# A change to a kernel

A Trainium2 kernel in raw Bass. Each change is traced through the code before it is run; then its result is given, and at the end why.

## The inputs

From the reference program:

~~~python
kernel_name = 'mk_xattn_seq_d1_seqx_r2_e184a8'
~~~

The reference program's inputs, by name, type and shape:

~~~text
x: float32 [2, 2048, 640]
ctx_2048: float32 [2, 154, 1024]
L0_xattn_Wq: float32 [640, 640]
L0_xattn_Wk: float32 [640, 1024]
L0_xattn_Wv: float32 [640, 1024]
L0_xattn_Wk_ip: float32 [640, 1024]
L0_xattn_Wv_ip: float32 [640, 1024]
L0_xattn_Wo: float32 [640, 640]
L0_xattn_bo: float32 [640]
~~~

## The kernel

This version passes the check below.

~~~python
from contextlib import ExitStack
import numpy as np
import concourse.bass as bass
from concourse import mybir
ACT = mybir.ActivationFunctionType
ALU = mybir.AluOpType
AXIS = mybir.AxisListType
F32 = mybir.dt.float32
F32R = mybir.dt.float32r
P = 128
BATCHES, SEQ, C, CTX_C = 2, 2048, 640, 1024
HEADS, KEYS, BRANCHES = 20, 77, 2
D = C // HEADS
SCALE = float(np.float32(1.0) / np.sqrt(np.float32(D)))
GROUP = P // D
GROUPS = C // P
CTX_CHUNKS = CTX_C // P
N = 256
SUB = N // P
TILES = BATCHES * SEQ // N
STEPS = TILES // BATCHES
UNITS = TILES * GROUPS
BLK = BRANCHES * KEYS
SHIFT_ROW = 3 * D
STACK = SHIFT_ROW + BRANCHES
PASSES = 3
STEPS_OF_PRODUCT = PASSES * GROUPS
MAX_ITEMS = GROUP + 1
SPREAD_LAG = 5
OUT_LAG = 10
HALF = D // 2
WARM_UP = 7
PIECES = [(0, 1), (1, 2), (2, 4), (4, 6), (6, 8)]
DMA = 16
class Unit:
    def __init__(self, t, c):
        carry, c = divmod(c, GROUPS * BATCHES)
        self.t, self.c = t + carry, c
        self.batch, self.g = divmod(c, GROUPS)
        self.slot = c % 2
        self.fixed = isinstance(self.t, int)
    def plus(self, k):
        return Unit(self.t, self.c + k)
    def tile_plus(self, k):
        return Unit(self.t, self.c - self.g + k * GROUPS)
    def number(self, scale=1, plus=0):
        return self.t * (GROUPS * BATCHES * scale) + (self.c * scale + plus)
    def tile(self, scale=1, plus=0):
        return self.t * (BATCHES * scale) + (self.batch * scale + plus)
    def uses_of_slot(self, scale=1):
        return self.t * (GROUPS * BATCHES // 2 * scale) + (self.c // 2 + 1) * scale
    def exists(self):
        return not self.fixed or 0 <= self.t < STEPS
def wait(eng, sem, value):
    if not isinstance(value, int) or value > 0:
        eng.wait_ge(sem, value)
def build(nc, x_d, ctx_d, wq_d, wk_d, wv_d, wo_d, bo_d, out_d):
    with ExitStack() as stack:
        def sbuf(name, shape, dt=F32, scope=stack):
            return scope.enter_context(nc.sbuf_tensor(name, shape, dt))
        def psum(name):
            return stack.enter_context(nc.psum_tensor(name, [P, 512], F32))
        def sem(name):
            return stack.enter_context(nc.semaphore(name))
        wq_hi = sbuf("wq_hi", [P, GROUPS, C], F32R)
        wo_hi = sbuf("wo_hi", [P, GROUPS, C], F32R)
        with ExitStack() as raw:
            wq_raw = sbuf("wq_raw", [P, GROUPS, C], scope=raw)
            wo_raw = sbuf("wo_raw", [P, GROUPS, C], scope=raw)
        wq_lo = sbuf("wq_lo", [P, GROUPS, C], F32R)
        wo_lo = sbuf("wo_lo", [P, GROUPS, C], F32R)
        k_stack = sbuf("k_stack", [P, BRANCHES, HEADS, BATCHES, KEYS], F32R)
        k_heads = sbuf("k_heads", [P, GROUPS, BATCHES, BRANCHES, KEYS], F32R)
        v = sbuf("v", [P, BRANCHES, BATCHES, C])
        bo = sbuf("bo", [P, GROUPS])
        ident = sbuf("ident", [P, P])
        sum_first = sbuf("sum_first", [P, D])
        sum_one = sbuf("sum_one", [P, 2 * D])
        low_rows = sbuf("low_rows", [P, 1])
        spread = sbuf("spread", [P, GROUPS, GROUP, D], F32R)
        x_raw = sbuf("x_raw", [P, GROUPS, N])
        x_hi = sbuf("x_hi", [P, BATCHES, GROUPS, N], F32R)
        x_lo = sbuf("x_lo", [P, BATCHES, GROUPS, N], F32R)
        q_hi = sbuf("q_hi", [P, 2, N], F32R)
        q_stack = sbuf("q_stack", [P, 2, GROUP, N], F32R)
        row_max = sbuf("row_max", [P, 2, BRANCHES, GROUP, SUB])
        max_rows = sbuf("max_rows", [BRANCHES * SUB * GROUP, 2, P], F32R)
        with ExitStack() as before:
            stage = [sbuf(f"stage{i}", [P, CTX_CHUNKS * C], scope=before) for i in range(BRANCHES)]
            ctx = sbuf("ctx", [P, BRANCHES, CTX_CHUNKS, BATCHES, KEYS], scope=before)
        probs = sbuf("probs", [P, GROUP, BRANCHES * N])
        scaled = sbuf("scaled", [P, 2, BRANCHES * N])
        attn_hi = sbuf("attn_hi", [P, BATCHES, GROUPS, N], F32R)
        pv_sb = sbuf("pv_sb", [P, GROUPS, BRANCHES * N])
        attn_lo = sbuf("attn_lo", [P, BATCHES, GROUPS, N], F32R)
        res = sbuf("res", [P, GROUPS, N])
        inv = sbuf("inv", [P, BRANCHES * N])
        inv_parts = sbuf("inv_parts", [P, BRANCHES * N], F32R)
        y = sbuf("y", [P, 2, N])
        v_chan = [stage[0][:, (GROUP + 2) * BRANCHES * N + br * GROUPS * BATCHES * KEYS:][:, 0:GROUPS * BATCHES * KEYS]
                  .rearrange("p (g n) -> p g n", g=GROUPS) for br in range(BRANCHES)]
        q_ps = psum("q_ps")
        x_ps = psum("x_ps")
        a_ps = [psum("a_ps0"), psum("a_ps1")]
        b_ps = [psum("b_ps0"), psum("b_ps1")]
        pv_ps = psum("pv_ps")
        sum_ps = psum("sum_ps")
        x_loaded = sem("x_loaded")
        wq_loaded, wo_loaded = sem("wq_loaded"), sem("wo_loaded")
        bo_loaded = sem("bo_loaded")
        ctx_loaded = [[sem(f"ctx_loaded{br}_{n}") for n in range(len(PIECES))] for br in range(BRANCHES)]
        wk_loaded = [[sem(f"wk_loaded{br}_{n}") for n in range(len(PIECES))] for br in range(BRANCHES)]
        wv_loaded = [[sem(f"wv_loaded{br}_{n}") for n in range(len(PIECES))] for br in range(BRANCHES)]
        wq_hi_done, wq_lo_done = sem("wq_hi_done"), sem("wq_lo_done")
        wo_hi_done, wo_lo_done = sem("wo_hi_done"), sem("wo_lo_done")
        consts = sem("consts")
        low_rows_done = sem("low_rows_done")
        shift_done = sem("shift_done")
        rows_picked = sem("rows_picked")
        k_acc = sem("k_acc")
        k_hi_done = sem("k_hi_done")
        k_lo_done = sem("k_lo_done")
        k_copied = [sem(f"k_copied{n}") for n in range(2)]
        v_acc = sem("v_acc")
        v_kept = [sem(f"v_kept{n}") for n in range(2)]
        v_turned = sem("v_turned")
        v_done = [sem(f"v_done{n}") for n in range(2)]
        v_zeroed = sem("v_zeroed")
        probs_zeroed = sem("probs_zeroed")
        x_hi_done, x_lo_done = sem("x_hi_done"), sem("x_lo_done")
        q_acc = sem("q_acc")
        q_hi_done = sem("q_hi_done")
        q_top_done = sem("q_top_done")
        q_low_done = sem("q_low_done")
        q_third = [sem(f"q_third{s}") for s in range(2)]
        max_ready, max_turned_over = sem("max_ready"), sem("max_turned_over")
        first_max_ready = sem("first_max_ready")
        max_read = sem("max_read")
        max_in = [sem(f"max_in{s}") for s in range(2)]
        b_ready, b_drained = sem("b_ready"), sem("b_drained")
        pv_ready = sem("pv_ready")
        pv_drained = sem("pv_drained")
        inv_done = sem("inv_done")
        sums_ready = sem("sums_ready")
        inv_spread = sem("inv_spread")
        out_ready = sem("out_ready")
        scaled_done = sem("scaled_done")
        y_done = sem("y_done")
        y_added = sem("y_added")
        last_added = sem("last_added")
        attn_done = sem("attn_done")
        attn_hi_done, attn_lo_done = sem("attn_hi_done"), sem("attn_lo_done")
        res_loaded = [sem(f"res_loaded{m}") for m in range(GROUPS)]
        stored = sem("stored")
        INV_STEPS = BRANCHES + 2
        K_ITEMS = BRANCHES * GROUPS
        max_banks = [*b_ps, *a_ps]
        k_banks = [a_ps, b_ps]
        v_banks = [[pv_ps, sum_ps], b_ps]
        turn_banks = [x_ps, pv_ps, sum_ps]
        def group_cols(g):
            return slice(g // 2 * BATCHES * KEYS, (g // 2 + 1) * BATCHES * KEYS)
        LAST = Unit(STEPS - 1, GROUPS)
        last_out = [x_ps, pv_ps, x_ps, pv_ps, x_ps, *a_ps, *b_ps, q_ps]
        LAST_CHUNKS = [LAST.plus(m) for m in range(-GROUPS, GROUPS)]
        def last_place(c):
            return x_raw[:, c.g, :] if c.number() >= LAST.number() else res[:, c.g, :]
        block = stack.enter_context(nc.Block())
        def stages(emit):
            def pair(t):
                for c in range(GROUPS * BATCHES):
                    emit(Unit(t, c))
            pair(0)
            with emit.engine.Fori(1, STEPS - 1) as t:
                pair(t)
            pair(STEPS - 1)
        @block.sync
        def _(sp):
            def pieces(weights, br, loaded, parts=range(len(PIECES)), with_ctx=False):
                w = stage[br][:].rearrange("p (k c) -> p k c", k=CTX_CHUNKS)
                for n in parts:
                    first, end = PIECES[n]
                    if with_ctx:
                        sp.dma_start(ctx[:, br, first:end], ctx_d[:, br, first:end]).then_inc(ctx_loaded[br][n], DMA)
                    sp.dma_start(w[:, first:end], weights[br, :, first:end]).then_inc(loaded[br][n], DMA)
            pieces(wk_d, 0, wk_loaded, with_ctx=True)
            pieces(wk_d, 1, wk_loaded, with_ctx=True)
            sp.wait_ge(k_acc, 1)
            pieces(wv_d, 0, wv_loaded, range(3))
            sp.dma_start(wq_raw[:], wq_d).then_inc(wq_loaded, DMA)
            pieces(wv_d, 0, wv_loaded, range(3, 4))
            sp.dma_start(x_raw[:], x_d[0, 0]).then_inc(x_loaded, DMA)
            pieces(wv_d, 0, wv_loaded, range(4, len(PIECES)))
            sp.dma_start(bo[:], bo_d).then_inc(bo_loaded, DMA)
            sp.wait_ge(k_acc, 2)
            pieces(wv_d, 1, wv_loaded)
            sp.dma_start(wo_raw[:], wo_d).then_inc(wo_loaded, DMA)
            sp.wait_ge(x_lo_done, 1)
            sp.dma_start(x_raw[:], x_d[0, 1]).then_inc(x_loaded, DMA)
            def maxima(u):
                wait(sp, max_read, u.number(MAX_ITEMS, MAX_ITEMS))
                sp.dma_start(q_stack[SHIFT_ROW:STACK, u.slot].bitcast(F32),
                             max_rows[:, u.slot, :].bitcast(F32)).then_inc(max_in[u.slot], DMA)
            def store(c):
                wait(sp, y_added, c.number(1, 1))
                sp.dma_start(out_d[c.t, c.batch, :, c.g, :], res[:, c.g, :]).then_inc(stored, DMA)
            def load_residual(c):
                wait(sp, stored, c.number(DMA, (1 - GROUPS) * DMA))
                if c.fixed and c.number() == 0:
                    sp.wait_ge(v_acc, BRANCHES)
                sp.dma_start(res[:, c.g, :], x_d[c.t, c.batch, :, c.g, :]).then_inc(res_loaded[c.g], DMA)
            def third_block(u):
                wait(sp, q_top_done, u.number(1, 1))
                sp.dma_start(q_stack[2 * D:3 * D, u.slot].bitcast(F32),
                             q_stack[0:D, u.slot].bitcast(F32)).then_inc(q_third[u.slot], DMA)
            def emit(u):
                ahead = u.tile_plus(2)
                if u.plus(1).exists():
                    maxima(u.plus(1))
                if u.plus(2).exists():
                    third_block(u.plus(2))
                if u.plus(-OUT_LAG).exists():
                    store(u.plus(-OUT_LAG))
                if u.plus(GROUPS - OUT_LAG).exists():
                    load_residual(u.plus(GROUPS - OUT_LAG))
                if u.g == 2 and ahead.exists():
                    wait(sp, x_lo_done, u.tile(1, 2))
                    sp.dma_start(x_raw[:], x_d[ahead.t, ahead.batch]).then_inc(x_loaded, DMA)
            third_block(Unit(0, 0))
            maxima(Unit(0, 0))
            third_block(Unit(0, 1))
            emit.engine = sp
            stages(emit)
            for n, c in enumerate(LAST_CHUNKS):
                sp.wait_ge(last_added, n + 1)
                sp.dma_start(out_d[c.t, c.batch, :, c.g, :], last_place(c)).then_inc(stored, DMA)
            sp.wait_ge(stored, TILES * GROUPS * DMA)
        @block.gpsimd
        def _(pool):
            nc.gpsimd.memset(ident[:], 0.0).then_inc(consts, 1)
            pool.wait_ge(consts, 1)
            nc.gpsimd.affine_select(out=ident[:], in_=ident[:], compare_op=ALU.not_equal, fill=1.0, base=0,
                                    pattern=[[-1, P]], channel_multiplier=1).then_inc(consts, 1)
            nc.gpsimd.memset(sum_one[:], 0.0).then_inc(consts, 1)
            nc.gpsimd.memset(sum_first[:], 1.0).then_inc(consts, 1)
            pool.wait_ge(consts, 4)
            nc.gpsimd.memset(sum_one[:, D - 1:2 * D:HALF], 1.0).then_inc(consts, 1)
            for c in (0, HALF):
                nc.gpsimd.memset(sum_first[:, c + 1:c + GROUPS], 0.0).then_inc(consts, 1)
            nc.gpsimd.memset(spread[:].bitcast(F32), 0.0).then_inc(consts, 1)
            for step, row in enumerate((0, HALF)):
                pool.wait_ge(consts, 8 + step)
                nc.gpsimd.affine_select(out=spread[:], in_=spread[:], compare_op=ALU.not_equal, fill=1.0, base=-row,
                                        pattern=[[-1, GROUPS], [-D, GROUP], [0, D]],
                                        channel_multiplier=1).then_inc(consts, 1)
            def split_x(u):
                wait(pool, x_hi_done, u.tile(1, 1))
                nc.gpsimd.tensor_tensor(x_lo[:, u.batch], x_raw[:], x_hi[:, u.batch].bitcast(F32),
                                        ALU.subtract).then_inc(x_lo_done, 1)
            def add_branches(u):
                wait(pool, scaled_done, u.number(1, 1))
                s = u.slot
                nc.gpsimd.tensor_tensor(scaled[:, s, 0:N], scaled[:, s, 0:N], scaled[:, s, N:2 * N],
                                        ALU.add).then_inc(attn_done, 1)
            def attn_low(u):
                wait(pool, attn_hi_done, u.number(1, 1))
                nc.gpsimd.tensor_tensor(attn_lo[:, u.batch, u.g, :], scaled[:, u.slot, 0:N],
                                        attn_hi[:, u.batch, u.g, :].bitcast(F32), ALU.subtract).then_inc(attn_lo_done, 1)
            def add_residual(c):
                wait(pool, y_done, c.number(1, 1))
                wait(pool, res_loaded[c.g], c.tile(DMA, DMA))
                nc.gpsimd.tensor_tensor(res[:, c.g, :], y[:, c.slot, :], res[:, c.g, :], ALU.add).then_inc(y_added, 1)
            def emit(u):
                ahead, norm, chunk = u.tile_plus(1), u.plus(-SPREAD_LAG), u.plus(-OUT_LAG)
                if norm.plus(-1).exists():
                    if u.g == 1:
                        add_branches(norm.plus(-1))
                    attn_low(norm.plus(-1))
                if norm.exists() and u.g != 0:
                    add_branches(norm)
                if u.g == 1 and ahead.exists() and not (u.fixed and u.number() == 1):
                    split_x(ahead)
                if chunk.exists():
                    add_residual(chunk)
            split_x(Unit(0, 0))
            split_x(Unit(0, GROUPS))
            emit.engine = pool
            stages(emit)
            attn_low(LAST.plus(-1))
            add_branches(LAST)
            for g in range(GROUPS):
                if g + 1 < GROUPS:
                    add_branches(LAST.plus(g + 1))
                attn_low(LAST.plus(g))
        @block.scalar
        def _(act):
            def q_high(u):
                wait(act, q_acc, u.number(1, 1))
                wait(act, max_ready, u.number(1, -1))
                wait(act, q_low_done, u.number(1, -1))
                nc.scalar.activation(q_hi[:, u.slot, :], q_ps[:, 0:N], ACT.Copy).then_inc(q_hi_done, 1)
            def q_top(u):
                wait(act, b_ready, u.number(GROUP, -GROUP))
                wait(act, q_hi_done, u.number(1, 1))
                for j in range(GROUP):
                    done = nc.scalar.activation(q_stack[0:D, u.slot, j, :],
                                                q_hi[j * D:(j + 1) * D, u.slot, :].bitcast(F32), ACT.Copy)
                done.then_inc(q_top_done, 1)
            def exp(u, j):
                wait(act, b_ready, u.number(GROUP, j + 1))
                if j == 0:
                    wait(act, pv_ready, u.number())
                nc.scalar.activation(probs[0:KEYS, j, :], b_ps[j % 2][0:KEYS, :], ACT.Exp).then_inc(b_drained, 1)
            def keep_pv(u):
                wait(act, pv_ready, u.number(1, 1))
                wait(act, scaled_done, u.number(1, 1 - SPREAD_LAG))
                nc.scalar.activation(pv_sb[:, u.g, :], pv_ps[:], ACT.Copy).then_inc(pv_drained, 1)
            def split_x(u):
                wait(act, x_loaded, u.tile(DMA, DMA))
                wait(act, q_acc, u.number(1, -GROUPS))
                nc.scalar.activation(x_hi[:, u.batch], x_raw[:], ACT.Copy).then_inc(x_hi_done, 1)
            def add_bias(c):
                wait(act, out_ready, c.number(1, 1))
                nc.scalar.activation(y[:, c.slot, :], x_ps[:, 0:N], ACT.Identity, bias=bo[:, c.g:c.g + 1]).then_inc(y_done, 1)
            def attn_high(u):
                wait(act, attn_done, u.number(1, 1))
                nc.scalar.activation(attn_hi[:, u.batch, u.g, :], scaled[:, u.slot, 0:N], ACT.Copy).then_inc(attn_hi_done, 1)
            def emit(u):
                ahead, nxt = u.tile_plus(2), u.plus(2)
                norm, chunk = u.plus(-1 - SPREAD_LAG), u.plus(-OUT_LAG)
                exp(u, 0)
                exp(u, 1)
                if u.plus(-1).exists():
                    keep_pv(u.plus(-1))
                exp(u, 2)
                if norm.exists() and u.g != 1:
                    attn_high(norm)
                exp(u, 3)
                if nxt.exists():
                    q_high(nxt)
                    q_top(nxt)
                if norm.exists() and u.g == 1:
                    attn_high(norm)
                if chunk.exists():
                    add_bias(chunk)
                if u.g == GROUPS - 1 and ahead.exists():
                    split_x(ahead)
                if u.fixed and u.number() == 0:
                    split_x(Unit(0, GROUPS))
                if u.fixed and u.number() in range(GROUPS):
                    weight_high(wo_hi[:, u.g], wo_raw[:, u.g], wo_loaded, wo_hi_done)
            def weight_high(hi, raw, loaded, done):
                act.wait_ge(loaded, DMA)
                nc.scalar.activation(hi, raw, ACT.Copy).then_inc(done, 1)
            def keys_high(item):
                br, g = divmod(item, GROUPS)
                act.wait_ge(k_acc, br + 1)
                if g >= 2:
                    act.wait_ge(k_lo_done, item - 1)
                nc.scalar.activation(k_heads[:, g, :, br, :],
                                     k_banks[br][g % 2][:, group_cols(g)].rearrange("p (b n) -> p b n", b=BATCHES),
                                     ACT.Copy, scale=SCALE).then_inc(k_hi_done, 1)
            def keys_top(item):
                br, g = divmod(item, GROUPS)
                act.wait_ge(k_hi_done, item + 1)
                for j in range(GROUP):
                    nc.scalar.activation(k_stack[0:D, br, g * GROUP + j],
                                         k_heads[j * D:(j + 1) * D, g, :, br, :].bitcast(F32),
                                         ACT.Copy).then_inc(k_copied[0], 1)
            def keep_v(br):
                act.wait_ge(v_acc, br + 1)
                nc.scalar.activation(v_chan[br][:, 0::2],
                                     v_banks[br][0][:, 0:3 * BATCHES * KEYS].rearrange("p (g n) -> p g n", g=3),
                                     ACT.Copy).then_inc(v_kept[0], 1)
            def place_v(item):
                br, g = divmod(item, GROUPS)
                act.wait_ge(v_turned, item + 1)
                nc.scalar.activation(v[0:KEYS, br, :, g * P:(g + 1) * P],
                                     turn_banks[item % 3][0:KEYS, 0:BATCHES * P].rearrange("p (b c) -> p b c", b=BATCHES),
                                     ACT.Copy).then_inc(v_done[0], 1)
            act.wait_ge(consts, 2)
            act.wait_ge(shift_done, 1)
            for br in range(BRANCHES):
                nc.scalar.activation(k_stack[SHIFT_ROW:STACK, br], k_stack[SHIFT_ROW:STACK, br].bitcast(F32), ACT.Copy,
                                     scale=ident[SHIFT_ROW:STACK, SHIFT_ROW + br:SHIFT_ROW + br + 1]).then_inc(rows_picked, 1)
            text_items, ip_items = range(GROUPS), range(GROUPS, K_ITEMS)
            for item in text_items:
                keys_high(item)
            for item in text_items:
                keys_top(item)
            for item in ip_items:
                keys_high(item)
            weight_high(wq_hi[:], wq_raw[:], wq_loaded, wq_hi_done)
            split_x(Unit(0, 0))
            for item in ip_items:
                keys_top(item)
            keep_v(0)
            q_high(Unit(0, 0))
            q_top(Unit(0, 0))
            act.wait_ge(v_zeroed, 1)
            for item in range(0, GROUPS, 2):
                place_v(item)
            keep_v(1)
            q_high(Unit(0, 1))
            for item in range(GROUPS + 1, K_ITEMS, 2):
                place_v(item)
            q_top(Unit(0, 1))
            act.wait_ge(probs_zeroed, 1)
            act.wait_ge(bo_loaded, DMA)
            emit.engine = act
            stages(emit)
            keep_pv(LAST.plus(GROUPS - 1))
            for g in range(-1, GROUPS):
                attn_high(LAST.plus(g))
        @block.vector
        def _(dve):
            nc.vector.memset(k_stack[SHIFT_ROW:STACK].bitcast(F32), -1.0).then_inc(shift_done, 1)
            nc.vector.memset(v[64:P], 0.0).then_inc(v_zeroed, 1)
            dve.wait_ge(consts, 2)
            nc.vector.tensor_reduce(low_rows[:], ident[:].rearrange("p (j d) -> p j d", j=GROUP)[:, :, HALF:], AXIS.XY,
                                    ALU.add, negate=True).then_inc(low_rows_done, 1)
            def weight_low(hi, raw, lo, hi_done, count, done):
                dve.wait_ge(hi_done, count)
                nc.vector.tensor_tensor(lo, raw, hi.bitcast(F32), ALU.subtract).then_inc(done, 1)
            def q_low(u):
                wait(dve, q_hi_done, u.number(1, 1))
                wait(dve, b_ready, u.number(GROUP, -GROUP))
                for j in range(GROUP):
                    rows = slice(j * D, (j + 1) * D)
                    done = nc.vector.tensor_tensor(q_stack[D:2 * D, u.slot, j, :], q_ps[rows, 0:N],
                                                   q_hi[rows, u.slot, :].bitcast(F32), ALU.subtract)
                done.then_inc(q_low_done, 1)
            def max_piece(u, j, bank):
                if not (u.fixed and u.number() == 0):
                    wait(dve, max_ready, u.number(1, 1))
                nc.vector.tensor_reduce(row_max[:, u.slot, :, j, :].rearrange("p r s -> p s r"),
                                        bank[:, 0:SUB * BLK].rearrange("p (s r n) -> p s r n", s=SUB, r=BRANCHES),
                                        AXIS.X, ALU.max).then_inc(max_read, 1)
            def max_turned(u):
                wait(dve, max_turned_over, u.number(1, 1))
                wait(dve, max_in[u.slot], u.uses_of_slot(DMA) - DMA)
                nc.vector.tensor_copy(max_rows[:, u.slot, :],
                                      a_ps[0][0:BRANCHES * SUB * GROUP, 0:P]).then_inc(max_read, 1)
            def invert_branch(u, br):
                wait(dve, sums_ready, u.tile(1, 1))
                half = slice(br * N, (br + 1) * N)
                nc.vector.reciprocal(inv[:, half], sum_ps[:, half]).then_inc(inv_done, 1)
            def split_inverse(u):
                wait(dve, inv_spread, u.number())
                wait(dve, inv_done, u.tile(INV_STEPS, BRANCHES))
                nc.vector.tensor_copy(inv_parts[:], inv[:]).then_inc(inv_done, 1)
                wait(dve, inv_done, u.tile(INV_STEPS, BRANCHES + 1))
                nc.vector.scalar_tensor_tensor(out=inv_parts[:], in0=inv_parts[:].bitcast(F32), scalar=low_rows[:],
                                               in1=inv[:], op0=ALU.mult, op1=ALU.add).then_inc(inv_done, 1)
            def normalise(u, bank=a_ps[1]):
                wait(dve, inv_spread, u.number(1, 1))
                wait(dve, pv_drained, u.number(1, 1))
                wait(dve, attn_lo_done, u.number(1, -1))
                nc.vector.tensor_tensor(scaled[:, u.slot, :], bank[:], pv_sb[:, u.g, :],
                                        ALU.mult).then_inc(scaled_done, 1)
            def finish_last(n):
                c = LAST_CHUNKS[n]
                dve.wait_ge(out_ready, c.number(1, 1))
                if c.number() < LAST.number():
                    dve.wait_ge(res_loaded[c.g], c.tile(DMA, DMA))
                nc.vector.scalar_tensor_tensor(out=last_place(c), in0=last_out[n][:, 0:N], scalar=bo[:, c.g:c.g + 1],
                                               in1=last_place(c), op0=ALU.add, op1=ALU.add).then_inc(last_added, 1)
            def emit(u):
                norm, nxt, ahead, before = u.plus(-SPREAD_LAG), u.plus(1), u.plus(2), u.tile_plus(-1)
                inverting = u.g == 0 and before.exists()
                if inverting:
                    invert_branch(before, 0)
                if nxt.exists():
                    max_turned(nxt)
                if inverting:
                    invert_branch(before, 1)
                if u.g == 1 and norm.exists():
                    normalise(norm.plus(-1))
                if u.g != 0 and norm.exists():
                    normalise(norm)
                if ahead.exists():
                    q_low(ahead)
                    for j in (0, 1):
                        max_piece(ahead, j, max_banks[j])
                if inverting:
                    split_inverse(before)
                if ahead.exists():
                    for j in (2, 3):
                        max_piece(ahead, j, max_banks[j])
                if u.fixed and u.number() in range(GROUPS):
                    weight_low(wo_hi[:, u.g], wo_raw[:, u.g], wo_lo[:, u.g], wo_hi_done, u.g + 1, wo_lo_done)
            def keys_low(item):
                br, g = divmod(item, GROUPS)
                dve.wait_ge(k_hi_done, item + 1)
                for j in range(GROUP):
                    rows = slice(j * D, (j + 1) * D)
                    done = nc.vector.scalar_tensor_tensor(
                        out=k_stack[2 * D:3 * D, br, g * GROUP + j],
                        in0=k_banks[br][g % 2][rows, group_cols(g)].rearrange("p (b n) -> p b n", b=BATCHES),
                        scalar=SCALE, in1=k_heads[rows, g, :, br, :].bitcast(F32), op0=ALU.mult, op1=ALU.subtract)
                done.then_inc(k_lo_done, 1)
            def keys_second(item):
                br, g = divmod(item, GROUPS)
                for j in range(GROUP):
                    nc.vector.tensor_copy(k_stack[D:2 * D, br, g * GROUP + j],
                                          k_heads[j * D:(j + 1) * D, g, :, br, :].bitcast(F32)).then_inc(k_copied[1], 1)
            def keep_v(br):
                dve.wait_ge(v_acc, br + 1)
                nc.vector.tensor_copy(v_chan[br][:, 1::2],
                                      v_banks[br][1][:, 0:2 * BATCHES * KEYS].rearrange("p (g n) -> p g n", g=2)
                                      ).then_inc(v_kept[1], 1)
            def place_v(item):
                br, g = divmod(item, GROUPS)
                dve.wait_ge(v_turned, item + 1)
                nc.vector.tensor_copy(v[0:KEYS, br, :, g * P:(g + 1) * P],
                                      turn_banks[item % 3][0:KEYS, 0:BATCHES * P].rearrange("p (b c) -> p b c", b=BATCHES)
                                      ).then_inc(v_done[1], 1)
            text_items, ip_items = range(GROUPS), range(GROUPS, K_ITEMS)
            for item in text_items:
                keys_low(item)
            for item in text_items:
                keys_second(item)
            for item in ip_items:
                keys_low(item)
            weight_low(wq_hi[:], wq_raw[:], wq_lo[:], wq_hi_done, 1, wq_lo_done)
            for item in ip_items:
                keys_second(item)
            keep_v(0)
            q_low(Unit(0, 0))
            nc.vector.memset(probs[64:P], 0.0).then_inc(probs_zeroed, 1)
            for j in range(GROUP):
                dve.wait_ge(first_max_ready, j // 2 + 1)
                max_piece(Unit(0, 0), j, a_ps[j % 2])
            dve.wait_ge(v_zeroed, 1)
            max_turned(Unit(0, 0))
            for item in range(1, GROUPS, 2):
                place_v(item)
            keep_v(1)
            place_v(GROUPS)
            q_low(Unit(0, 1))
            for item in range(GROUPS + 2, K_ITEMS, 2):
                place_v(item)
            for j in range(GROUP):
                max_piece(Unit(0, 1), j, max_banks[j])
            dve.wait_ge(bo_loaded, DMA)
            dve.wait_ge(low_rows_done, 1)
            emit.engine = dve
            stages(emit)
            for br in range(BRANCHES):
                invert_branch(LAST, br)
            split_inverse(LAST)
            finish_last(0)
            normalise(LAST, sum_ps)
            for n in (1, 2):
                finish_last(n)
            for g in (1, 2, 3):
                normalise(LAST.plus(g), sum_ps)
                if g + 2 < GROUPS:
                    finish_last(g + 2)
            normalise(LAST.plus(4), sum_ps)
            for n in range(GROUPS, 2 * GROUPS):
                finish_last(n)
        @block.tensor
        def _(pe):
            LAST_CHUNK = PASSES * (GROUPS - 1)
            def product_step(n, out, hi, lo, moving_hi, moving_lo):
                kind, k = divmod(n, GROUPS - 1) if n < LAST_CHUNK else (n - LAST_CHUNK, GROUPS - 1)
                return nc.tensor.matmul(out, (lo if kind == 1 else hi)(k), (moving_lo if kind == 2 else moving_hi)(k),
                                        start=(n == 0), stop=(n == STEPS_OF_PRODUCT - 1), skip_group_check=True)
            def project_q(u, first=0, end=STEPS_OF_PRODUCT):
                if not u.exists():
                    return
                cols = slice(u.g * P, (u.g + 1) * P)
                if first == 0:
                    if u.g == 0:
                        wait(pe, x_lo_done, u.tile(1, 1))
                    wait(pe, q_low_done, u.number())
                for n in range(first, end):
                    done = product_step(n, q_ps[:, 0:N], lambda k: wq_hi[:, k, cols], lambda k: wq_lo[:, k, cols],
                                        lambda k: x_hi[:, u.batch, k, :], lambda k: x_lo[:, u.batch, k, :])
                if end == STEPS_OF_PRODUCT:
                    done.then_inc(q_acc, 1)
            def max_matmuls(u, heads, banks):
                for sub in range(SUB):
                    for j, bank in zip(heads, banks):
                        rows = slice(j * D, (j + 1) * D)
                        done = nc.tensor.matmul(bank[:, sub * BLK:(sub + 1) * BLK],
                                                q_hi[rows, u.slot, sub * P:(sub + 1) * P],
                                                k_heads[rows, u.g, u.batch].rearrange("p r n -> p (r n)"),
                                                start=True, stop=True, skip_group_check=True)
                return done
            def max_scores(u):
                wait(pe, q_hi_done, u.number(1, 1))
                wait(pe, max_read, u.number(MAX_ITEMS))
                wait(pe, scaled_done, u.number(1, -1 - SPREAD_LAG - (u.plus(-2).g == 0)))
                wait(pe, b_drained, u.number(GROUP, -GROUP))
                max_matmuls(u, range(GROUP), max_banks).then_inc(max_ready, 1)
            def turn_maxima(u):
                wait(pe, max_read, u.number(MAX_ITEMS, GROUP))
                nc.tensor.transpose(a_ps[0][0:BRANCHES * SUB * GROUP, 0:P],
                                    row_max[:, u.slot].rearrange("p r j s -> p (r j s)"), ident[:]
                                    ).then_inc(max_turned_over, 1)
            def scores(u, j):
                if j == 0:
                    wait(pe, q_third[u.slot], u.uses_of_slot(DMA))
                    wait(pe, max_in[u.slot], u.uses_of_slot(DMA))
                if u.plus(1).exists():
                    if j < 2:
                        wait(pe, max_read, u.number(MAX_ITEMS, MAX_ITEMS + j + 1))
                elif j == 0:
                    wait(pe, q_low_done, u.number(1, 1))
                if j >= 2 or not u.plus(1).exists():
                    wait(pe, b_drained, u.number(GROUP, j - 1))
                for br in range(BRANCHES):
                    done = nc.tensor.matmul(b_ps[j % 2][0:KEYS, br * N:(br + 1) * N],
                                            k_stack[0:STACK, br, u.g * GROUP + j, u.batch, :],
                                            q_stack[0:STACK, u.slot, j, :], start=True, stop=True)
                done.then_inc(b_ready, 1)
            def row_sums(u):
                if not u.plus(2).exists():
                    wait(pe, b_drained, u.number(GROUP, GROUP))
                if u.g == 0:
                    wait(pe, inv_done, u.tile(INV_STEPS, BRANCHES - INV_STEPS))
                if u.fixed and u.number() == 0:
                    for n in range(2):
                        pe.wait_ge(v_done[n], K_ITEMS // 2)
                first, last = u.g == 0, u.g == GROUPS - 1
                for j in range(GROUP):
                    done = nc.tensor.matmul(sum_ps[j * D:(j + 1) * D, :],
                                            sum_first[:] if first else sum_one[:, D - 1 - u.g:2 * D - 1 - u.g],
                                            probs[:, j, :], start=first, stop=last, skip_group_check=True)
                if last:
                    done.then_inc(sums_ready, 1)
            def weigh_values(u):
                wait(pe, pv_drained, u.number())
                for br in range(BRANCHES):
                    for j in range(GROUP):
                        h = u.g * GROUP + j
                        done = nc.tensor.matmul(pv_ps[j * D:(j + 1) * D, br * N:(br + 1) * N],
                                                v[:, br, u.batch, h * D:(h + 1) * D],
                                                probs[:, j, br * N:(br + 1) * N], start=True, stop=True)
                done.then_inc(pv_ready, 1)
            def spread_matmuls(u, bank):
                sel = spread[:, u.g].rearrange("p j d -> p (j d)")
                nc.tensor.matmul(bank[:], sel, inv_parts[:], start=True, stop=True).then_inc(inv_spread, 1)
            def spread_inverse(u):
                if u.g == 0:
                    wait(pe, inv_done, u.tile(INV_STEPS, INV_STEPS))
                if u.g == 1 or not u.plus(SPREAD_LAG + 1).exists():
                    wait(pe, scaled_done, u.number())
                spread_matmuls(u, a_ps[1])
            def project_out(c):
                wait(pe, y_done, c.number())
                out_chunk(c, x_ps)
            def out_chunk(c, bank):
                cols = slice(c.g * P, (c.g + 1) * P)
                for n in range(STEPS_OF_PRODUCT):
                    if c.g == 0 and n == 0:
                        wait(pe, attn_hi_done, c.number(1, GROUPS - 1))
                    if c.g == 0 and n == 2 * (GROUPS - 1):
                        wait(pe, attn_lo_done, c.number(1, GROUPS - 1))
                    if c.g == 0 and n == LAST_CHUNK:
                        wait(pe, attn_hi_done, c.number(1, GROUPS))
                    if c.g == 0 and n == STEPS_OF_PRODUCT - 1:
                        wait(pe, attn_lo_done, c.number(1, GROUPS))
                    done = product_step(n, bank[:, 0:N], lambda k: wo_hi[:, k, cols], lambda k: wo_lo[:, k, cols],
                                        lambda k: attn_hi[:, c.batch, k, :], lambda k: attn_lo[:, c.batch, k, :])
                done.then_inc(out_ready, 1)
            def end_last_tiles():
                def spread_last(g):
                    if g == 0:
                        pe.wait_ge(inv_done, LAST.tile(INV_STEPS, INV_STEPS))
                    else:
                        pe.wait_ge(scaled_done, LAST.number(1, g))
                    spread_matmuls(LAST.plus(g), sum_ps)
                def grow(k):
                    pe.wait_ge(attn_hi_done, LAST.number(1, k + 1))
                    chunks = [(bank[:, 0:N], slice(m * P, (m + 1) * P)) for m, bank in enumerate(last_out[GROUPS:])]
                    for out, cols in chunks:
                        for w in (wo_hi, wo_lo):
                            nc.tensor.matmul(out, w[:, k, cols], attn_hi[:, LAST.batch, k, :],
                                             start=(k == 0 and w is wo_hi), stop=False, skip_group_check=True)
                    pe.wait_ge(attn_lo_done, LAST.number(1, k + 1))
                    for out, cols in chunks:
                        done = nc.tensor.matmul(out, wo_hi[:, k, cols], attn_lo[:, LAST.batch, k, :], start=False,
                                                stop=(k == GROUPS - 1), skip_group_check=True)
                        if k == GROUPS - 1:
                            done.then_inc(out_ready, 1)
                def chunk(n):
                    if n == 0:
                        pe.wait_ge(y_done, LAST.number(1, -GROUPS))
                    elif n == 1:
                        pe.wait_ge(pv_drained, UNITS)
                    else:
                        pe.wait_ge(last_added, n - 1)
                    out_chunk(LAST_CHUNKS[n], last_out[n])
                chunk(0)
                chunk(1)
                spread_last(0)
                chunk(2)
                spread_last(1)
                chunk(3)
                spread_last(2)
                grow(0)
                chunk(4)
                spread_last(3)
                grow(1)
                spread_last(4)
                for k in range(2, GROUPS):
                    grow(k)
            def emit(u):
                nxt, norm, chunk = u.plus(1), u.plus(-SPREAD_LAG), u.plus(-OUT_LAG)
                scores(u, 0)
                project_q(u.plus(2), 0, 3)
                scores(u, 1)
                project_q(u.plus(2), 3, 7)
                if nxt.exists():
                    turn_maxima(nxt)
                if u.g == 1 and norm.exists():
                    spread_inverse(norm.plus(-1))
                scores(u, 2)
                project_q(u.plus(2), 7, 11)
                scores(u, 3)
                project_q(u.plus(2), 11)
                if u.g != 0 and norm.exists():
                    spread_inverse(norm)
                if chunk.exists():
                    project_out(chunk)
                if u.plus(2).exists():
                    max_scores(u.plus(2))
                row_sums(u)
                weigh_values(u)
                if u.fixed and u.number() == OUT_LAG - 1:
                    pe.wait_ge(wo_lo_done, GROUPS)
            def project_ctx(banks, weights_loaded, br, chunks, done_sem):
                w = stage[br][:].rearrange("p (k c) -> p k c", k=CTX_CHUNKS)
                for k in chunks:
                    for n, (first, _) in enumerate(PIECES):
                        if k == first:
                            pe.wait_ge(ctx_loaded[br][n], DMA)
                            pe.wait_ge(weights_loaded[br][n], DMA)
                    for g in range(GROUPS):
                        done = nc.tensor.matmul(banks[g % 2][:, group_cols(g)], w[:, k, g * P:(g + 1) * P],
                                                ctx[:, br, k].rearrange("p b n -> p (b n)"), start=(k == 0 and g < 2),
                                                stop=(k == CTX_CHUNKS - 1), skip_group_check=True)
                    if k == CTX_CHUNKS - 1:
                        done.then_inc(done_sem, 1)
            def turn_v(item):
                br, g = divmod(item, GROUPS)
                pe.wait_ge(v_kept[g % 2], br + 1)
                if item >= 3:
                    pe.wait_ge(v_done[(item - 3) % 2], (item - 3) // 2 + 1)
                for b in range(BATCHES):
                    done = nc.tensor.transpose(turn_banks[item % 3][0:KEYS, b * P:(b + 1) * P],
                                               v_chan[br][:, g, b * KEYS:(b + 1) * KEYS], ident[:])
                done.then_inc(v_turned, 1)
            pe.wait_ge(consts, 2)
            for _ in range(WARM_UP):
                nc.tensor.matmul(x_ps[:, 0:P], ident[:], ident[:], start=True, stop=True)
            for br in range(BRANCHES):
                project_ctx(k_banks[br], wk_loaded, br, range(CTX_CHUNKS), k_acc)
            project_ctx(v_banks[0], wv_loaded, 0, range(CTX_CHUNKS), v_acc)
            pe.wait_ge(k_lo_done, K_ITEMS)
            pe.wait_ge(consts, 10)
            first = Unit(0, 0)
            def project_ip_values(first_chunk, end):
                project_ctx(v_banks[1], wv_loaded, 1, range(first_chunk, end), v_acc)
            project_ip_values(0, 1)
            pe.wait_ge(wq_lo_done, 1)
            project_q(first)
            project_ip_values(1, 4)
            wait(pe, q_hi_done, 1)
            max_matmuls(first, (0, 1), a_ps).then_inc(first_max_ready, 1)
            project_ip_values(4, 5)
            wait(pe, max_read, 2)
            max_matmuls(first, (2, 3), a_ps).then_inc(first_max_ready, 1)
            project_ip_values(5, 6)
            turn_maxima(first)
            turn_v(0)
            turn_v(1)
            project_ip_values(6, 7)
            for item in range(2, GROUPS):
                turn_v(item)
            project_ip_values(7, CTX_CHUNKS)
            project_q(first.plus(1))
            for item in range(GROUPS, K_ITEMS):
                turn_v(item)
            pe.wait_ge(max_read, MAX_ITEMS)
            wait(pe, q_hi_done, 2)
            max_matmuls(first.plus(1), range(GROUP), max_banks).then_inc(max_ready, 2)
            for n in range(2):
                pe.wait_ge(k_copied[n], K_ITEMS * GROUP)
            pe.wait_ge(rows_picked, BRANCHES)
            emit.engine = pe
            stages(emit)
            end_last_tiles()
def kernel(x, ctx_2048, L0_xattn_Wq, L0_xattn_Wk, L0_xattn_Wv, L0_xattn_Wk_ip, L0_xattn_Wv_ip, L0_xattn_Wo, L0_xattn_bo):
    import concourse.bacc as bacc
    from concourse.bass_utils import run_bass_kernel_spmd
    def chunked(w):
        w = np.asarray(w)
        return np.ascontiguousarray(w.T.reshape(w.shape[1] // P, P, w.shape[0]).transpose(1, 0, 2))
    x = np.asarray(x)
    ctx = np.asarray(ctx_2048)
    arrays = {
        "x_in": np.ascontiguousarray(x.reshape(BATCHES, STEPS, N, GROUPS, P).transpose(1, 0, 4, 3, 2)),
        "ctx_in": np.ascontiguousarray(ctx.reshape(BATCHES, BRANCHES, KEYS, CTX_CHUNKS, P).transpose(4, 1, 3, 0, 2)),
        "wq_in": chunked(L0_xattn_Wq),
        "wk_in": np.stack([chunked(L0_xattn_Wk), chunked(L0_xattn_Wk_ip)]),
        "wv_in": np.stack([chunked(L0_xattn_Wv), chunked(L0_xattn_Wv_ip)]),
        "wo_in": chunked(L0_xattn_Wo),
        "bo_in": np.ascontiguousarray(np.asarray(L0_xattn_bo).reshape(GROUPS, P).T),
    }
    nc = bacc.Bacc("TRN2", target_bir_lowering=False, num_devices=1)
    args = [nc.dram_tensor(name, a.shape, mybir.dt.from_np(a.dtype), kind="ExternalInput").ap()
            for name, a in arrays.items()]
    out = nc.dram_tensor("y_out", (STEPS, BATCHES, P, GROUPS, N), F32, kind="ExternalOutput").ap()
    build(nc, *args, out)
    y = run_bass_kernel_spmd(nc, [arrays], core_ids=[0]).results[0]["y_out"]
    return np.ascontiguousarray(y.transpose(1, 0, 4, 3, 2)).reshape(BATCHES, SEQ, C)
~~~

## The check

Each version is built for the chip and then run in the instruction-level simulator with its race detector on. The run must end, and the outputs must be finite and agree with the reference within bounds. A version can fail by a data race, a semaphore race, a deadlock, NaN or inf, wrong values, a read of memory that it has not written, or a refusal by the build. The simulator fills memory that was never written with NaN and refuses most reads of bytes that still belong to an earlier tile.

## Change 1, to the kernel above

~~~diff
--- before.py
+++ after.py
@@ -28,6 +28,7 @@
 MAX_ITEMS = GROUP + 1
 SPREAD_LAG = 5
 OUT_LAG = 10
+STORE_LAG = 11
 HALF = D // 2
 WARM_UP = 7
 PIECES = [(0, 1), (1, 2), (2, 4), (4, 6), (6, 8)]
@@ -166,12 +167,13 @@
         def last_place(c):
             return x_raw[:, c.g, :] if c.number() >= LAST.number() else res[:, c.g, :]
         block = stack.enter_context(nc.Block())
-        def stages(emit):
+        def stages(emit, peeled=1):
             def pair(t):
                 for c in range(GROUPS * BATCHES):
                     emit(Unit(t, c))
-            pair(0)
-            with emit.engine.Fori(1, STEPS - 1) as t:
+            for t in range(peeled):
+                pair(t)
+            with emit.engine.Fori(peeled, STEPS - 1) as t:
                 pair(t)
             pair(STEPS - 1)
         @block.sync
@@ -201,9 +203,10 @@
                 wait(sp, max_read, u.number(MAX_ITEMS, MAX_ITEMS))
                 sp.dma_start(q_stack[SHIFT_ROW:STACK, u.slot].bitcast(F32),
                              max_rows[:, u.slot, :].bitcast(F32)).then_inc(max_in[u.slot], DMA)
+            out_tiles = out_d.rearrange("s b p g n -> (s b) p g n")
             def store(c):
                 wait(sp, y_added, c.number(1, 1))
-                sp.dma_start(out_d[c.t, c.batch, :, c.g, :], res[:, c.g, :]).then_inc(stored, DMA)
+                sp.dma_start(out_tiles[c.tile(), :, c.g, :], res[:, c.g, :]).then_inc(stored, DMA)
             def load_residual(c):
                 wait(sp, stored, c.number(DMA, (1 - GROUPS) * DMA))
                 if c.fixed and c.number() == 0:
@@ -217,20 +220,23 @@
                 ahead = u.tile_plus(2)
                 if u.plus(1).exists():
                     maxima(u.plus(1))
-                if u.plus(2).exists():
-                    third_block(u.plus(2))
-                if u.plus(-OUT_LAG).exists():
-                    store(u.plus(-OUT_LAG))
-                if u.plus(GROUPS - OUT_LAG).exists():
-                    load_residual(u.plus(GROUPS - OUT_LAG))
+                if u.plus(-STORE_LAG).exists():
+                    store(u.plus(-STORE_LAG))
+                if u.plus(GROUPS - STORE_LAG - 1).exists():
+                    load_residual(u.plus(GROUPS - STORE_LAG - 1))
                 if u.g == 2 and ahead.exists():
                     wait(sp, x_lo_done, u.tile(1, 2))
                     sp.dma_start(x_raw[:], x_d[ahead.t, ahead.batch]).then_inc(x_loaded, DMA)
+                if u.plus(2).exists():
+                    third_block(u.plus(2))
             third_block(Unit(0, 0))
             maxima(Unit(0, 0))
             third_block(Unit(0, 1))
             emit.engine = sp
-            stages(emit)
+            stages(emit, 2)
+            load_residual(LAST.plus(-2))
+            store(LAST.plus(GROUPS - STORE_LAG))
+            load_residual(LAST.plus(-1))
             for n, c in enumerate(LAST_CHUNKS):
                 sp.wait_ge(last_added, n + 1)
                 sp.dma_start(out_d[c.t, c.batch, :, c.g, :], last_place(c)).then_inc(stored, DMA)
@@ -649,12 +655,13 @@
                 if u.g == 1 or not u.plus(SPREAD_LAG + 1).exists():
                     wait(pe, scaled_done, u.number())
                 spread_matmuls(u, a_ps[1])
-            def project_out(c):
-                wait(pe, y_done, c.number())
-                out_chunk(c, x_ps)
-            def out_chunk(c, bank):
+            def project_out(c, first=0, end=STEPS_OF_PRODUCT):
+                if first == 0:
+                    wait(pe, y_done, c.number())
+                out_chunk(c, x_ps, first, end)
+            def out_chunk(c, bank, first=0, end=STEPS_OF_PRODUCT):
                 cols = slice(c.g * P, (c.g + 1) * P)
-                for n in range(STEPS_OF_PRODUCT):
+                for n in range(first, end):
                     if c.g == 0 and n == 0:
                         wait(pe, attn_hi_done, c.number(1, GROUPS - 1))
                     if c.g == 0 and n == 2 * (GROUPS - 1):
@@ -665,7 +672,8 @@
                         wait(pe, attn_lo_done, c.number(1, GROUPS))
                     done = product_step(n, bank[:, 0:N], lambda k: wo_hi[:, k, cols], lambda k: wo_lo[:, k, cols],
                                         lambda k: attn_hi[:, c.batch, k, :], lambda k: attn_lo[:, c.batch, k, :])
-                done.then_inc(out_ready, 1)
+                if end == STEPS_OF_PRODUCT:
+                    done.then_inc(out_ready, 1)
             def end_last_tiles():
                 def spread_last(g):
                     if g == 0:
@@ -722,10 +730,14 @@
                 project_q(u.plus(2), 7, 11)
                 scores(u, 3)
                 project_q(u.plus(2), 11)
-                if u.g != 0 and norm.exists():
+                if u.g > 1 and norm.exists():
                     spread_inverse(norm)
                 if chunk.exists():
-                    project_out(chunk)
+                    project_out(chunk, 0, 6)
+                if u.g == 1 and norm.exists():
+                    spread_inverse(norm)
+                if chunk.exists():
+                    project_out(chunk, 6)
                 if u.plus(2).exists():
                     max_scores(u.plus(2))
                 row_sums(u)
~~~

### Trace

1. The diff, hunk by hunk.
 - (a) `STORE_LAG = 11` is added.
 - (b) `stages(emit, peeled=1)` unrolls `peeled` pairs, and the loop becomes `Fori(peeled, STEPS - 1)`.
 - (c) `store` writes `out_tiles[c.tile(), ...]`, a merged view of `out_d`; it reads `res` and increments `stored`.
 - (d) In the SP `emit`, the store moves from chunk u-10 to u-11 and the residual load from u-5 to u-7. `third_block(u+2)` moves to the end (q_stack, `q_top_done`, `q_third`).
 - (e) SP uses `stages(emit, 2)` and gains an epilogue of one load, one store and one load (`res`, `stored`, `res_loaded`).
 - (f) `project_out` and `out_chunk` take `first`/`end`; `out_ready` is incremented only at the end (bank x_ps).
 - (g) On PE, the spread for u.g == 1 moves between steps 0-5 and 6-14 of the output product (bank a_ps1).

2. Hunk (b) with (d). Does a loop trip reach a nonexistent chunk? For SP at t=2, c=0, `u.plus(-11)` gives divmod(-11, 10) = (-2, 9), so Unit(0, 9), number 9. That chunk exists. With one peeled pair, t=1 would have given tile pair -1, so the second peel is needed. In the fixed pair t=1, u=10 gives Unit(-1, 9), which `exists()` rejects, and u=11 gives chunk 0. The other engines keep `peeled=1`, and their deepest lag of 10 reaches t-1 >= 0.

3. Hunk (c). Shape of `out_d` is (8, 2, 128, 5, 256). Merging `s b` gives index s*2 + b. `c.tile()` is t*2 + batch. Chunk 69 is Unit(6, 9): batch 1, g 4, tile 13, the same bytes as out_d[6, 1]. Largest tile reached through `store` is 13, below 16. The access is in bounds and names the same rows.

4. Hunk (d), counts of chunks. `store` runs for u = 11..79, chunks 0..68. `GROUPS - STORE_LAG - 1` is -7, so loads run for u = 7..79, chunks 0..72. Epilogue: LAST is number 75, so `LAST.plus(-2)` is 73, `LAST.plus(GROUPS - STORE_LAG)` is 69, `LAST.plus(-1)` is 74. Stores total 70 and the final ten make 80, matching `TILES * GROUPS * DMA`. Loads cover 0..74; chunks 75..79 take their residual from x_raw. Nothing is missing or doubled.

5. Does the pool find its residual in time? `add_residual(u-10)` waits on `res_loaded[c.g]` for its own tile. That load was issued in SP's emit of u-3. Chunk 0's load waits `v_acc >= 2` at u=7, where c is fixed, so the guard for `res`, which lies on the bytes of `ctx`, is kept.

6. Now the wait in the load: `wait(sp, stored, c.number(DMA, (1 - GROUPS) * DMA))`, that is (c-4)*16: stores 0..c-5 complete. In the old order at unit u, chunk u-10 is stored, then load(u-5) waits (u-9)*16. Stores issued by then are 0..u-10, exactly u-9 of them. The wait covered every increment issued, so nothing else could supply it.
 New order at unit u: store(u-11), then load(u-7), waiting (u-11)*16. Stores issued by then are 0..u-11, which is u-10 of them. One more is in flight than the wait counts.

7. By hand, first trips.
 - u=11: `store(0)` issued; load(4) waits (4-4)*16 = 0, so no wait at all.
 - u=12: `store(1)` waits `y_added >= 2`, then is issued; load(5) waits `stored >= 16`.
 Is store 0 known complete before store 1 is issued? Between them SP executes the zero wait, the x load at u.g == 2 (u=12 comes after its own load, u=11 has g 1), `third_block(13)` and `maxima(13)`. None waits on `stored`. So store 0 and store 1 may both be in flight on `stored` when SP waits for 16.

8. Does same-queue issue order close that? The Trainium skill's DMA page says it does not: completion is not FIFO per issuing engine. It also says two DMAs in flight on one semaphore let the later one's engine completions fill the earlier one's count, and asks for one semaphore per in-flight slot. Store 1's increments can therefore help meet the 16 meant for store 0.
 Load(5) then writes `res[:, 0, :]`, the source of store 0, which may not have completed. That overlap of load 5 with store 0 would be caused by the ambiguous wait.

9. A middle trip, t=3, c=0 (u=30): `store(19)`, then load(23) waits 19*16, stores 0..18. Store 18 was issued at u=29; the load there waited only for 18*16, stores 0..17. Stores 18 and 19 are both open. The pattern repeats at every unit from 12 to 79.
 Epilogue: load(73) waits 69*16 with 69 stores issued, exact; store(69); load(74) waits 70*16, exact. That load-before-store order is sound there, but the loop body places the store first.

10. The moved `third_block(u+2)`: it waits `q_top_done`, set by ACT in its emit(u). The waits now ahead of it are `y_added` for u-11 (pool emit u-1), `stored`, and `x_lo_done` for the next tile (pool, u.g == 1). None depends on scores of u+2, the consumer of `q_third`. No cycle appears.

11. Hunks (f) and (g). Steps 0-5 start the group in x_ps at n == 0; spread writes a_ps1, another bank, so its start flag leaves x_ps's bits alone. `out_ready` fires once, at step 14. The moved spread still waits `scaled_done` for norm's predecessor, whose DVE producer needs `inv_spread`, `pv_drained` and `attn_lo_done`, none of which hangs on this output product. `max_scores`, which also writes a_ps1, stays after it and keeps its `scaled_done` wait. At u=6 there is no chunk, and the spread stands alone. These close.

12. Weighing. The output split, the peel, the indices and the moved third block hold. The fault is the `stored` wait in `load_residual`, one store short of what has been issued, first at u=12 (load 5 against stores 0 and 1). It is a wait that increments of different DMAs can meet; the overlap of load 5 with store 0 on `res` follows from it and ranks second. The forecast is a semaphore race on `stored`.

Verdict before the run: it fails with a semaphore race (chance of passing: 10 in 100).

### Result

The version failed with a semaphore race.

~~~text
SemaphoreRace: SP (I-161) waits for semaphore $189 stored >= 16, which can be met by SP (I-152) (incremented it to 16) and also by SP (I-159) (incremented it to 32): on hardware the wait may pass after either.
~~~

## Trying a fix

Steps 7 and 12 found this. Waiting I-161, `stored >= 16`, is load 5's wait at u=12; I-152 (to 16) and I-159 (to 32) are likely stores 0 and 1. The load must wait before its unit's store is issued, as the epilogue already does.

~~~diff
--- before.py
+++ after.py
@@ -221,8 +221,8 @@
                 if u.plus(1).exists():
                     maxima(u.plus(1))
+                if u.plus(GROUPS - STORE_LAG - 1).exists():
+                    load_residual(u.plus(GROUPS - STORE_LAG - 1))
                 if u.plus(-STORE_LAG).exists():
                     store(u.plus(-STORE_LAG))
-                if u.plus(GROUPS - STORE_LAG - 1).exists():
-                    load_residual(u.plus(GROUPS - STORE_LAG - 1))
                 if u.g == 2 and ahead.exists():
                     wait(sp, x_lo_done, u.tile(1, 2))
~~~

At unit u the load of chunk u-7 waits (u-11)*16 with exactly stores 0..u-12 issued, so only counted increments can meet it. Store u-12 last used the same `res` slice. The epilogue continues exactly: 69 stores, then 70. The remaining risk is a cycle through the later store or a fault hidden in the moved third block or spread; neither store nor load waits on anything from this unit's end. Chance of passing: 93 in 100.

The patched version passed the check.

The run confirms that exchanging load and store leaves no race on `stored` in the simulator; the patched version was not run on a chip. The patch cures the fault and keeps the change's lags. It gives up the overlap of two stores in flight, since each load now awaits every store issued before the next one goes out. Semaphores per `res` slice, as `res_loaded` has, were another place to mend. The third block and the split product were not tested alone.

## Why change 1 failed

The Trainium skill's DMA page gives the rule: DMAs in flight on one semaphore can fill each other's count. Before change 1, each load awaited every store issued, which protected the same line. On a chip the wait can pass before store 0 has finished. Damage to `res[:, 0, :]` is not settled: within one ring a later write comes after an earlier read, but nothing is ordered across engines.

The trace in hindsight. Steps 6 and 7 decided it, with the recount of stores issued against stores awaited and the first bad trip.

Step 7 has one slip that changes nothing: it lists the x load among what SP executes between store 0 and store 1, but, as its own parenthesis shows, none falls there.

The patched version, with only the load and store exchanged, passed with the second peel, the merged output view, the epilogue, the moved `third_block` and the split output product in place. The simulator found no fault in them together. The overlap of load 5 with store 0 on `res`, ranked second, was not what the run reported; the patch makes the wait before load 5 exact.

To carry over. When a change alters the order or lag of DMAs that share one completion semaphore, count the DMAs issued before each wait: if more are issued than the wait covers, and no earlier wait orders them, a later one can meet it.
